# A change to a kernel

A Trainium2 kernel in Tile for eight cores. Each change is traced through the code before it is run; then its result is given, and at the end why.

## The inputs

From the reference program:

~~~python
kernel_name = 'mk_xattn_ffn_d1_seqx_r4_22b2cf'
~~~

The reference program's inputs, by name, type and shape, before any split over the cores:

~~~text
x: bfloat16 [16, 256, 256]
ctx_1024: bfloat16 [16, 120, 256]
L0_xattn_Wq: bfloat16 [256, 256]
L0_xattn_bq: bfloat16 [256]
L0_xattn_Wk: bfloat16 [256, 256]
L0_xattn_bk: bfloat16 [256]
L0_xattn_Wv: bfloat16 [256, 256]
L0_xattn_bv: bfloat16 [256]
L0_ffn_Wr: bfloat16 [8, 256]
L0_ffn_br: bfloat16 [8]
L0_ffn_W1: bfloat16 [8, 1024, 256]
L0_ffn_b1: bfloat16 [8, 1024]
L0_ffn_W2: bfloat16 [8, 256, 1024]
L0_ffn_b2: bfloat16 [8, 256]
L0_ffn_ln_w: bfloat16 [256]
L0_ffn_ln_b: bfloat16 [256]
~~~

## The kernel

This version passes the check below.

~~~python
import concourse.bass as bass
import concourse.tile as tile
from concourse import mybir
from concourse.libnrt import PhysicalAddress, get_dma_mask_from_physical, logical_to_physical_core_id
from concourse.masks import make_identity, make_upper_triangular
BF = mybir.dt.bfloat16
F16 = mybir.dt.float16
F32 = mybir.dt.float32
I32 = mybir.dt.int32
U32 = mybir.dt.uint32
AF = mybir.ActivationFunctionType
ALU = mybir.AluOpType
AX = mybir.AxisListType
PSUM = bass.MemoryType.PSUM
ENG = mybir.EngineType
NT = 4
E = 8
S = 120
NTOK = 512
TB = 256
NB = 4
CHECKED = "counts and offsets of a one-hot matrix over 512 slots"
LNEXP = "natural_log_exp_and_others"
def input_shard_spec():
    eight = ("core_a", "core_b", "hbm")
    return {"x": (eight, None, None), "ctx_1024": (eight, None, None)}
def kernel(tc, ins, outs):
    nc = tc.nc
    pe, act, dve, pool, sp = nc.tensor, nc.scalar, nc.vector, nc.gpsimd, nc.sync
    x = ins["x"][:, :, :].flatten_outer_dims()
    ctx = ins["ctx_1024"][:, :, :].flatten_outer_dims()
    out = outs[0][:, :, :].flatten_outer_dims()
    with tc.tile_pool(name="c", bufs=1) as cp, tc.tile_pool(name="wk", bufs=4) as wk, \
            tc.tile_pool(name="pf", bufs=2, space=PSUM) as pf, \
            tc.tile_pool(name="pj", bufs=1, space=PSUM) as pj, \
            tc.tile_pool(name="p1", bufs=3, space=PSUM) as p1, \
            tc.tile_pool(name="p2", bufs=2, space=PSUM) as p2:
        def T(shape, dt, name):
            return cp.tile(shape, dt, name=name)
        def P(shape, dt=F32, pool=pf, name="pf"):
            return pool.tile(shape, dt, name=name)
        def P1(shape, dt=F32):
            return p1.tile(shape, dt, name="p1")
        def P2(shape, dt=F32):
            return p2.tile(shape, dt, name="p2")
        act.preload_act_table_set(LNEXP)
        hot = T([128, 512], BF, "hot")
        dve.memset(hot[:], 0.5)
        eps = {}
        for j, v in enumerate((1e-5, 1e-12)):
            eps[v] = T([128, 1], F32, f"eps{j}")
            dve.memset(eps[v][:], v)
        def rsqrt(o, i, e):
            act.activation(o, i, AF.Ln, bias=eps[e][:])
            act.activation(o, o, AF.Exp, scale=-0.5)
        ctxT = T([128, 2, 240], BF, "ctxT")
        wvT = T([128, 2, 256], BF, "wvT")
        xT = T([128, 2, 512], BF, "xT")
        w1t = [T([128, 2, 1024], BF, f"w1t{e}") for e in range(E)]
        w2t = [T([128, 8, 256], BF, f"w2t{e}") for e in range(E)]
        xt = T([128, NT, 256], BF, "xt")
        wq = T([128, 2, 256], BF, "wq")
        wkk = T([128, 2, 256], BF, "wkk")
        vecs = T([98, 128], BF, "vecs")
        rows = T([1, 2, 256], BF, "rows")
        lnw = T([128, 256], BF, "lnw")
        lnb = T([128, 256], BF, "lnb")
        bqc = T([128, 2], BF, "bqc")
        act.dma_start(out=wq[:], in_=ins["L0_xattn_Wq"][:, :].rearrange("(c p) d -> p c d", p=128))
        sp.dma_start_transpose(out=ctxT[:], in_=ctx)
        act.dma_start(out=wkk[:], in_=ins["L0_xattn_Wk"][:, :].rearrange("(c p) d -> p c d", p=128))
        sp.dma_start_transpose(out=xT[:], in_=x)
        for b in range(2):
            act.dma_start(out=xt[:, 2 * b:2 * b + 2, :].rearrange("p j d -> p (j d)"), in_=x[256 * b:256 * b + 256, :].rearrange("(p j) d -> p (j d)", j=2))
        sp.dma_start_transpose(out=wvT[:], in_=ins["L0_xattn_Wv"][:, :])
        pool.dma_start(out=bqc[:], in_=ins["L0_xattn_bq"][:].rearrange("(c p) -> p c", p=128))
        idb = T([128, 128], BF, "idb")
        make_identity(nc, idb[:])
        pool.dma_start(out=rows[:, 0, :], in_=ins["L0_xattn_bv"][:].unsqueeze(0))
        pool.dma_start(out=vecs[64:66, :], in_=ins["L0_xattn_bq"][:].rearrange("(c p) -> c p", p=128))
        pool.dma_start(out=vecs[82:98, :], in_=ins["L0_ffn_Wr"][:, :].rearrange("e (c p) -> (e c) p", p=128))
        pool.dma_start(out=vecs[66:82, :], in_=ins["L0_ffn_b2"][:, :].rearrange("e (c p) -> (e c) p", p=128))
        pool.dma_start(out=vecs[0:64, :], in_=ins["L0_ffn_b1"][:, :].rearrange("e (c p) -> (e c) p", p=128))
        pool.dma_start(out=rows[:, 1, 0:8], in_=ins["L0_ffn_br"][:].unsqueeze(0))
        pool.dma_start(out=lnw[:], in_=ins["L0_ffn_ln_w"][:].unsqueeze(0).broadcast_to([128, 256]))
        pool.dma_start(out=lnb[:], in_=ins["L0_ffn_ln_b"][:].unsqueeze(0).broadcast_to([128, 256]))
        for e in range(E):
            sp.dma_start_transpose(out=w1t[e][:], in_=ins["L0_ffn_W1"][e])
            sp.dma_start_transpose(out=w2t[e][:], in_=ins["L0_ffn_W2"][e])
        idh = T([128, 128], F16, "idh")
        make_identity(nc, idh[:])
        ustr = T([128, 128], F16, "ustr")
        make_upper_triangular(nc, ustr[:], val=1.0, diag=False)
        ones = T([128, 128], F16, "ones")
        dve.memset(ones[:], 1.0)
        onesr = T([1, 256], BF, "onesr")
        dve.memset(onesr[:], 1.0)
        zero8 = T([128, 8], F32, "zero8")
        dve.memset(zero8[:], 0.0)
        iota = T([128, 512], F16, "iota")
        pool.iota(iota[:], pattern=[[1, 512]], base=0, channel_multiplier=0, allow_small_or_imprecise_dtypes=True)
        iota8 = T([128, 8], F32, "iota8")
        pool.iota(iota8[:], pattern=[[1, 8]], base=0, channel_multiplier=0, allow_small_or_imprecise_dtypes=True)
        info = T([128, NT, 2, 2], F16, "info")
        for i in range(NT):
            for j in range(2):
                pool.iota(info[:, i, j, 0:1], pattern=[[0, 1]], base=128 * (i % 2), channel_multiplier=1, allow_small_or_imprecise_dtypes=True)
        yr = [T([128, 2, NTOK], BF, f"yr{e}") for e in range(E)]
        xg = [T([128, 2, 512 + TB], BF, f"xg{b}") for b in range(2)]
        yT = [T([128, 2, 512 + TB], BF, f"yT{b}") for b in range(2)]
        for b in range(2):
            pool.memset(xg[b][:, :, 512:], 0.0)
        for e in range(E):
            pool.memset(yr[e][:], 0.0)
        mv1 = T([128, NT, 2], F32, "mv1")
        rstd1 = T([128, NT], F32, "rstd1")
        x1 = T([128, NT, 256], F32, "x1")
        xn = T([128, NT, 256], F16, "xn")
        mv2 = T([128, NT, 2], F32, "mv2")
        rstd2 = T([128, NT], F32, "rstd2")
        nmr2 = T([128, NT], F32, "nmr2")
        sc = T([128, NT, S], F32, "sc")
        nm = T([128, NT], F32, "nm")
        prb = T([128, NT, S], BF, "prb")
        sm = T([128, NT], F32, "sm")
        rs1 = T([128, NT], F32, "rs1")
        pts = T([S, NT, 128], BF, "pts")
        xnT = T([128, NT, 2, 128], F16, "xnT")
        vals = T([128, NT, 8], F32, "vals")
        idx = T([128, NT, 8], U32, "idx")
        eq = T([128, 2, NT, 8], F32, "eq")
        msk = T([128, NT, 8], F16, "msk")
        base = T([128, NT, 8], F32, "base")
        tmp = T([128, 2, NT, 8], F32, "tmp")
        sl = T([128, 2, NT], F32, "sl")
        cnt = T([128, 2, 8], F32, "cnt")
        inc = T([128, 2, 8], F32, "inc")
        off = T([128, 2, 8], F32, "off")
        oh = [[T([128, 512], F16, f"oh{c}{i}") for i in range(NT)] for c in range(2)]
        dist = T([128, 512], F16, "dist")
        one1 = T([128, 1], F32, "one1")
        dve.memset(one1[:], 1.0)
        wqs = T([128, 2], F32, "wqs")
        junk = T([128, 256], BF, "junk")
        wqc = T([128, 2, 256], BF, "wqc")
        at = T([128, 2, 256], BF, "at")
        gk = T([128, 2, 240], BF, "gk")
        uc = T([128, 2], F32, "uc")
        ub = T([128, 2, 128], BF, "ub")
        vp = [T([S, 256], BF, f"vp{b}") for b in range(2)]
        cb = T([128, 240], F32, "cb")
        vcol = T([128, 98], F32, "vcol")
        wrT = T([128, 2, 8], F16, "wrT")
        brh = T([1, 8], F16, "brh")
        meta = T([1, 8, 4], I32, "meta")
        nts = T([1, 8], F32, "nts")
        dd, ex, den = (T([128, NT], F32, n) for n in ("dd", "ex", "den"))
        si = [T([128, NB, 2], F32, f"si{b}") for b in range(2)]
        C = [[T([128, TB], F16, f"C{b}{k}") for k in range(NB)] for b in range(2)]
        cold = pj.tile([128, 512], F32, name="cold")
        def heat(n, w=512):
            for _ in range(n):
                pe.matmul(cold[:, 0:w], lhsT=hot[:, 0:128], rhs=hot[:, 0:w], start=True, stop=True)
        def keys():
            act.activation(junk[:], wq[:, 0, :], AF.Copy, accum_out=wqs[:, 0:1])
            dve.tensor_reduce(out=wqs[:, 1:2], in_=wq[:, 1, :], axis=AX.X, op=ALU.add)
            for c in (1, 0):
                dve.tensor_scalar(out=wqc[:, c, :], in0=wq[:, c, :], scalar1=256.0, scalar2=wqs[:, c:c + 1], op0=ALU.mult, op1=ALU.subtract)
            pa = [P([128, 256]) for c in range(2)]
            for c in range(2):
                for k in (1, 0):
                    pe.matmul(pa[c][:], lhsT=wkk[:, k, c * 128:(c + 1) * 128], rhs=wqc[:, k, :], start=k == 1, stop=k == 0)
                act.mul(at[:, c, :], pa[c][:], 1.0 / 4096)
            ups = P2([128, 2])
            for c in range(2):
                for k in range(2):
                    pe.matmul(ups[:, c:c + 1], lhsT=wkk[:, k, c * 128:(c + 1) * 128], rhs=bqc[:, k:k + 1], start=k == 0, stop=k == 1)
            pg = [P1([128, 240]) for c in range(2)]
            for c in range(2):
                for k in range(2):
                    pe.matmul(pg[c][:], lhsT=at[:, k, c * 128:(c + 1) * 128], rhs=ctxT[:, k, :], start=k == 0, stop=k == 1)
                act.copy(gk[:, c, :], pg[c][:])
            sts = [wk.tile([128, 6], F32, name="st") for i in range(NT)]
            for i in range(2):
                dve.bn_stats(out=sts[i][:], in_=xt[:, i, :])
            dve.tensor_scalar(out=uc[:], in0=ups[:], scalar1=1.0 / 16, scalar2=None, op0=ALU.mult)
            for i in range(2):
                dve.bn_aggr(out=mv1[:, i, :], in_=sts[i][:])
            for c in range(2):
                dve.tensor_scalar(out=ub[:, c, :], in0=ones[:], scalar1=uc[:, c:c + 1], scalar2=None, op0=ALU.mult)
            pc = P2([128, 240])
            for k in range(2):
                pe.matmul(pc[:], lhsT=ub[:, k, :], rhs=ctxT[:, k, :], start=k == 0, stop=k == 1)
            rsqrt(rstd1[:, 0:2], mv1[:, 0:2, 1], 1e-5)
            dve.bn_stats(out=sts[2][:], in_=xt[:, 2, :])
            dve.tensor_copy(cb[:], pc[:])
            dve.bn_stats(out=sts[3][:], in_=xt[:, 3, :])
            for i in range(2, NT):
                dve.bn_aggr(out=mv1[:, i, :], in_=sts[i][:])
            rsqrt(rstd1[:, 2:4], mv1[:, 2:4, 1], 1e-5)
        def pair(b):
            return (2 * b, 2 * b + 1), slice(2 * b, 2 * b + 2)
        def scores(b):
            ti, bs = pair(b)
            ps = (P1 if b == 0 else P)([128, 2, S])
            for j, i in enumerate(ti):
                for k in range(2):
                    pe.matmul(ps[:, j, :], lhsT=xT[:, k, b * 256 + j:(b + 1) * 256:2], rhs=gk[:, k, b * S:(b + 1) * S], start=k == 0, stop=k == 1)
            for j, i in enumerate(ti):
                dve.scalar_tensor_tensor(out=sc[:, i, :], in0=ps[:, j, :], scalar=rstd1[:, i:i + 1], in1=cb[:, b * S:(b + 1) * S], op0=ALU.mult, op1=ALU.add)
            dve.tensor_reduce(out=nm[:, bs], in_=sc[:, bs, :], axis=AX.X, op=ALU.max, negate=True)
        def softmax(b):
            for i in pair(b)[0]:
                act.activation(prb[:, i, :], sc[:, i, :], AF.Exp, bias=nm[:, i:i + 1], accum_out=sm[:, i:i + 1])
        def values(b):
            ps = P1([128, 256])
            for k in range(2):
                pe.matmul(ps[0:S], lhsT=ctxT[:, k, b * S:(b + 1) * S], rhs=wvT[:, k, :], start=k == 0, stop=False)
            pe.matmul(ps[0:S], lhsT=onesr[:, 0:S], rhs=rows[:, 0, :], start=False, stop=True)
            act.copy(vp[b][:], ps[0:S])
        def columns():
            vps = P2([128, 98], BF)
            pe.transpose(vps[:], vecs[:], idb[0:98, 0:98])
            dve.tensor_copy(vcol[:], vps[:])
            for h in range(2):
                dve.tensor_copy(wrT[:, h, :], vcol[:, 82 + h:98:2])
            dve.tensor_copy(brh[:], rows[:, 1, 0:8])
        po = {}
        def attend(b):
            ti, bs = pair(b)
            pt = P([S, 2, 128], BF)
            for j, i in enumerate(ti):
                pe.transpose(pt[:, j, :], prb[:, i, :], idb[:])
            act.copy(pts[:, bs, :], pt[:])
            heat(2)
            po[b] = P1([128, 2, 256])
            for j, i in enumerate(ti):
                pe.matmul(po[b][:, j, :], lhsT=pts[:, i, :], rhs=vp[b][:], start=True, stop=True)
        def residual(b, only=None):
            ti, bs = pair(b)
            if not only:
                dve.reciprocal(rs1[:, bs], sm[:, bs])
            for j, i in enumerate(ti):
                if only == 1 - j:
                    continue
                dve.scalar_tensor_tensor(out=x1[:, i, :], in0=po[b][:, j, :], scalar=rs1[:, i:i + 1], in1=xt[:, i, :], op0=ALU.mult, op1=ALU.add)
        def stats2(b):
            ti, bs = pair(b)
            sts = [wk.tile([128, 6], F32, name="st") for i in ti]
            for j, i in enumerate(ti):
                dve.bn_stats(out=sts[j][:], in_=x1[:, i, :])
            for j, i in enumerate(ti):
                dve.bn_aggr(out=mv2[:, i, :], in_=sts[j][:])
            rsqrt(rstd2[:, bs], mv2[:, bs, 1], 1e-5)
        def normal(b):
            (a, c), bs = pair(b)
            dve.scalar_tensor_tensor(out=nmr2[:, c:c + 1], in0=mv2[:, c, 0:1], scalar=-1.0, in1=rstd2[:, c:c + 1], op0=ALU.mult, op1=ALU.mult)
            dve.tensor_scalar(out=xn[:, a, :], in0=x1[:, a, :], scalar1=mv2[:, a, 0:1], scalar2=rstd2[:, a:a + 1], op0=ALU.subtract, op1=ALU.mult)
            act.activation(xn[:, c, :], x1[:, c, :], AF.Identity, scale=rstd2[:, c:c + 1], bias=nmr2[:, c:c + 1])
        xp, lp, rk = {}, {}, {}
        def turn(b):
            ti, bs = pair(b)
            xp[b] = [P([128, 2, 128], F16) for j in range(2)]
            for j, i in enumerate(ti):
                for k in range(2):
                    pe.transpose(xp[b][j][:, k, :], xn[:, i, k * 128:(k + 1) * 128], idh[:])
            act.copy(xnT[:, ti[1]], xp[b][1][:])
            dve.tensor_copy(xnT[:, ti[0]], xp[b][0][:])
        def logits(b):
            ti, bs = pair(b)
            lp[b] = P2([128, 2, 8])
            for j, i in enumerate(ti):
                for k in range(2):
                    pe.matmul(lp[b][:, j, :], lhsT=xnT[:, i, k, :], rhs=wrT[:, k, :], start=k == 0, stop=False)
                pe.matmul(lp[b][:, j, :], lhsT=ones[0:1, :], rhs=brh[:], start=False, stop=True)
        def top(b):
            ti, bs = pair(b)
            for j, i in enumerate(ti):
                dve.max(out=vals[:, i, :], in_=lp[b][:, j, :])
            for j, i in enumerate(ti):
                dve.max_index(out=idx[:, i, :], in_max=vals[:, i, :], in_values=lp[b][:, j, :])
        def choose(b):
            ti, bs = pair(b)
            for c in range(2):
                dve.tensor_tensor(out=eq[:, c, bs, :], in0=iota8[:].unsqueeze(1).broadcast_to([128, 2, 8]), in1=idx[:, bs, c:c + 1].broadcast_to([128, 2, 8]), op=ALU.is_equal)
            dve.tensor_tensor(out=msk[:, bs, :], in0=eq[:, 0, bs, :], in1=eq[:, 1, bs, :], op=ALU.add)
            rk[b] = P1([128, 3, 8])
            for j, i in enumerate(ti):
                pe.matmul(rk[b][:, 2, :], lhsT=ones[:], rhs=msk[:, i, :], start=j == 0, stop=j == 1)
            pe.matmul(rk[b][:, 0:2, :], lhsT=ustr[:], rhs=msk[:, bs, :], start=True, stop=False)
            pe.matmul(rk[b][:, 1, :], lhsT=ones[:], rhs=msk[:, 2 * b, :], start=False, stop=True)
        def place(b):
            ti, bs = pair(b)
            dve.tensor_copy(cnt[:, b, :], rk[b][:, 2, :])
            yield
            dve.tensor_tensor_scan(out=inc[:, b, :], data0=cnt[:, b, :], data1=zero8[:], initial=0.0, op0=ALU.add, op1=ALU.add)
            yield
            dve.tensor_tensor(out=off[:, b, :], in0=inc[:, b, :], in1=cnt[:, b, :], op=ALU.subtract)
            yield
            dve.tensor_tensor(out=base[:, bs, :], in0=rk[b][:, 0:2, :], in1=off[:, b, :].unsqueeze(1).broadcast_to([128, 2, 8]), op=ALU.add)
            yield
            dve.tensor_tensor(out=tmp[:, :, bs, :], in0=eq[:, :, bs, :], in1=base[:, bs, :].unsqueeze(1).broadcast_to([128, 2, 2, 8]), op=ALU.mult)
            yield
            dve.tensor_reduce(out=sl[:, :, bs], in_=tmp[:, :, bs, :], axis=AX.X, op=ALU.add)
        def onehot(i, c):
            dve.tensor_scalar(out=oh[c][i][:], in0=iota[:], scalar1=sl[:, c, i:i + 1], scalar2=None, op0=ALU.is_equal)
        gp = {}
        def onehot_act(i, c):
            act.activation(dist[:], iota[:], AF.Abs, scale=-1.0, bias=sl[:, c, i:i + 1])
            act.activation(oh[c][i][:], dist[:], AF.Relu, scale=-1.0, bias=one1[:])
        def gather(b, j, cs=(0, 1)):
            if j == 0 and 0 in cs:
                gp[b] = [(P1 if b == 0 else P)([128, 512]) for k in range(2)]
            i = 2 * b + j
            for c in cs:
                for k in range(2):
                    pe.matmul(gp[b][k][:], lhsT=xn[:, i, k * 128:(k + 1) * 128], rhs=oh[c][i][:], start=j + c == 0, stop=j + c == 2)
        def words(part):
            if part == 0:
                dve.tensor_tensor(out=nts[:], in0=cnt[0:1, 0, :], in1=cnt[0:1, 1, :], op=ALU.add)
                dve.tensor_copy(meta[:, :, 2:4], off[0:1, :, :].rearrange("o b e -> o e b"))
                dve.tensor_scalar(out=meta[:, :, 1], in0=nts[:], scalar1=1.0, scalar2=None, op0=ALU.max)
                return
            dve.tensor_copy(meta[:, :, 0], cnt[0:1, 0, :])
        def loads(q, ap, bounds):
            _, vals = nc.values_load_multi_w_load_instructions(ap, engines=[q.engine], min_val=0, max_val=512, skip_runtime_bounds_check_because=CHECKED)
            return [nc.s_assert_within(v, lo, hi, skip_runtime_bounds_check_because=CHECKED) for v, (lo, hi) in zip(vals, bounds)]
        def sized(q, n, e):
            rg = q.shape_register(e)
            q.move_shape([rg], [[(1, n), (1, 1), (1, 1), (1, 1)]])
            return rg
        rp, ra = [], []
        def sizes(q):
            return loads(q, meta[0:1, :, 1], [(1, NTOK)] * E)
        def widen(q, ns, lst):
            lst.extend(sized(q, n, e) for e, n in enumerate(ns))
        def slots(b, spp, blocks):
            for bk in blocks:
                for z, (i, c) in enumerate((i, c) for i in (2 * b, 2 * b + 1) for c in range(2)):
                    pe.matmul(spp[:, bk, :], lhsT=oh[c][i][:, bk * 128:(bk + 1) * 128], rhs=info[:, i, c, :], start=z == 0, stop=z == 3)
            if blocks[-1] == NB - 1:
                dve.tensor_copy(si[b][:], spp[:])
        def combiner(b):
            for bk in range(NB):
                dve.tensor_scalar(out=C[b][bk][:], in0=iota[:, 0:TB], scalar1=si[b][:, bk, 0:1], scalar2=si[b][:, bk, 1:2], op0=ALU.is_equal, op1=ALU.mult)
        class Unit:
            def __init__(self, e):
                self.e = e
                n0, nt, o0, o1 = loads(dve, meta[0:1, e, :], [(0, TB), (1, NTOK), (0, 512), (0, 512)])
                self.n0, self.o0, self.o1 = n0, o0, o1
                self.rd = sized(dve, nt, e)
                if e < 5:
                    self.pn0, _, self.po0, self.po1 = loads(pool, meta[0:1, e, :], [(0, TB), (1, NTOK), (0, 512), (0, 512)])
                self.h = wk.tile([128, 8, NTOK], BF, name="h", bufs=3)
                self.xe = wk.tile([128, 2, NTOK], BF, name="xe", bufs=4)
            def fill(self, b):
                if b == 0:
                    dve.tensor_copy(self.xe[:, :, 0:TB], xg[0][:, :, bass.ds(self.o0, TB)])
                else:
                    dve.tensor_copy(self.xe[:, :, bass.ds(self.n0, TB)], xg[1][:, :, bass.ds(self.o1, TB)])
            def first(self, f):
                e = self.e
                o = p1.tile([128, NTOK], F32, name="p1")
                for k in range(2):
                    pe.matmul(o[:].shape_from_register(rp[e]), lhsT=w1t[e][:, k, f * 128:(f + 1) * 128], rhs=self.xe[:, k, :].shape_from_register(rp[e]), start=k == 0, stop=k == 1)
                act.activation(self.h[:, f, :].shape_from_register(ra[e]), o[:].shape_from_register(ra[e]), AF.Gelu, bias=vcol[:, e * 8 + f:e * 8 + f + 1])
            def second(self, f):
                e = self.e
                if f == 0:
                    pl, nme = (pf, "pf") if e % 2 == 0 else (p2, "p2")
                    self.ps2 = [pl.tile([128, NTOK], F32, name=nme) for h in range(2)]
                for h in range(2):
                    pe.matmul(self.ps2[h][:].shape_from_register(rp[e]), lhsT=w2t[e][:, f, h * 128:(h + 1) * 128], rhs=self.h[:, f, :].shape_from_register(rp[e]), start=f == 0, stop=f == 7)
                if f < 7:
                    return
                if e == E - 1:
                    act.activation(yr[e][:, 0, :].shape_from_register(ra[e]), self.ps2[0][:].shape_from_register(ra[e]), AF.Identity, bias=vcol[:, 66 + e * 2:67 + e * 2])
                for h in range(1 if e == E - 1 else 0, 2):
                    dve.tensor_scalar(out=yr[e][:, h, :].shape_from_register(self.rd), in0=self.ps2[h][:].shape_from_register(self.rd), scalar1=vcol[:, 66 + e * 2 + h:67 + e * 2 + h], scalar2=None, op0=ALU.add)
                if e == 5:
                    dve.memset(every[0][:, 0, 0:2], 0.0)
                if e < 5:
                    pool.tensor_copy(yT[0][:, :, bass.ds(self.po0, TB)], yr[e][:, :, 0:TB])
                    pool.tensor_copy(yT[1][:, :, bass.ds(self.po1, TB)], yr[e][:, :, bass.ds(self.pn0, TB)])
                else:
                    dve.tensor_copy(yT[0][:, :, bass.ds(self.o0, TB)], yr[e][:, :, 0:TB])
                    dve.tensor_copy(yT[1][:, :, bass.ds(self.o1, TB)], yr[e][:, :, bass.ds(self.n0, TB)])
        fin = T([128, NT, 256], BF, "fin")
        every = [T([128, 8, 256], BF, f"every{i}") for i in range(NT)]
        with tc.manual_schedule(engines={ENG.PE, ENG.Activation, ENG.DVE}):
            warm = T([128, 1], F32, "warm")
            heat(7)
            keys()
            heat(1)
            scores(0)
            values(0)
            softmax(0)
            scores(1)
            values(1)
            columns()
            heat(1)
            attend(0)
            softmax(1)
            attend(1)
            residual(0)
            stats2(0)
            residual(1, 0)
            normal(0)
            residual(1, 1)
            heat(6)
            turn(0)
            logits(0)
            stats2(1)
            top(0)
            heat(4)
            choose(0)
            normal(1)
            p0, q0 = place(0), place(1)
            for _ in range(4):
                next(p0)
            heat(3)
            turn(1)
            logits(1)
            next(p0)
            next(p0, None)
            onehot(0, 0)
            onehot_act(1, 0)
            top(1)
            gather(0, 0, (0,))
            choose(1)
            dve.tensor_tensor(out=dd[:], in0=vals[:, :, 1], in1=vals[:, :, 0], op=ALU.subtract)
            act.activation(ex[:], dd[:], AF.Exp)
            act.activation(warm[:], ex[:, 0:1], AF.Gelu)
            onehot(0, 1)
            for z, _ in enumerate(q0):
                if z == 1:
                    onehot(1, 1)
                if z == 2:
                    words(0)
                if z == 4:
                    words(1)
            gather(0, 0, (1,))
            gather(0, 1)
            npe = sizes(pe)
            widen(act, sizes(act), ra)
            (head,) = loads(act, meta[0:1, 0, 0:1], [(0, TB)])
            for k in range(2):
                act.copy(xg[0][:, k, 0:512], gp[0][k][:])
            for i in (2, 3):
                for c in range(2):
                    onehot(i, c)
            u = Unit(0)
            gather(1, 0)
            gather(1, 1)
            widen(pe, npe, rp)
            u.fill(0)
            dve.tensor_scalar(out=den[:], in0=ex[:], scalar1=1.0, scalar2=None, op0=ALU.add)
            dve.reciprocal(den[:], den[:])
            dve.tensor_copy(info[:, :, 0, 1], den[:])
            dve.tensor_tensor(out=info[:, :, 1, 1], in0=ex[:], in1=den[:], op=ALU.mult)
            dve.tensor_copy(u.xe[:, 0, bass.ds(u.n0, TB)], gp[1][0][:, 0:TB])
            act.copy(u.xe[:, 1, bass.ds(head, TB)], gp[1][1][:, 0:TB])
            for k in range(2):
                (act.copy if k == 0 else dve.tensor_copy)(xg[1][:, k, 0:512], gp[1][k][:])
            for i in range(NT):
                pool.tensor_tensor(out=x1[:, i, :], in0=x1[:, i, :], in1=lnb[:], op=ALU.add)
            slots(0, P2([128, NB, 2]), range(NB))
            units = [u]
            def prepare():
                n = Unit(len(units))
                for b in range(2):
                    n.fill(b)
                units.append(n)
            prepare()
            LAG = 3
            steps = [(e, f) for e in range(E) for f in range(8)]
            for t, (e, f) in enumerate(steps):
                units[e].first(f)
                if t >= LAG:
                    ep, fp = steps[t - LAG]
                    units[ep].second(fp)
                if e == 0:
                    if f < 3:
                        heat(1, 224)
                    if f == 7:
                        spt = pj.tile([128, NB, 2], F32, name="cold")
                if f == (1 if e == 0 else 4) and len(units) < E:
                    prepare()
                if f in (2, 3, 4, 5) and e == 1:
                    slots(1, spt, [f - 2])
                if f == 7 and e in (1, 2):
                    combiner(e - 1)
            for e, f in steps[-LAG:]:
                units[e].second(f)
            act.activation(warm[:], units[-1].h[:, 7, 0:1], AF.Sqrt, scale=0.0, bias=eps[1e-5][:])
            y = [T([128, NB, 256], BF, f"y{b}") for b in range(2)]
            zs = [P([128, 256]) for i in range(2)]
            for i in range(2):
                pe.matmul(zs[i][:], lhsT=idh[:], rhs=xn[:, i, :], start=True, stop=False)
            yp = {(b, q): (P1 if b == 0 else P2)([128, 2, 2, 128], BF) for b in range(2) for q in range(2)}
            for b in range(2):
                for bk in range(NB):
                    for h in range(2):
                        pe.transpose(yp[b, bk // 2][:, bk % 2, h, :], yT[b][:, h, bk * 128:(bk + 1) * 128], idb[:])
            for b in range(2):
                for q in range(2):
                    (act.copy if b == 1 else dve.tensor_copy)(y[b][:, 2 * q:2 * q + 2, :], yp[b, q][:].rearrange("p z a b -> p z (a b)"))
            for i in range(NT):
                b, j = divmod(i, 2)
                if i > 1:
                    zs.append(P1([128, 256]))
                    pe.matmul(zs[i][:], lhsT=idh[:], rhs=xn[:, i, :], start=True, stop=False)
                for bk in range(NB):
                    pe.matmul(zs[i][:], lhsT=C[b][bk][:, j * 128:(j + 1) * 128], rhs=y[b][:, bk, :], start=False, stop=bk == NB - 1)
            mv = [T([128, 2], F32, f"mv3{i}") for i in range(NT)]
            rs = [T([128, 1], F32, f"rs3{i}") for i in range(NT)]
            w = [T([128, 256], F32, f"w{i}") for i in range(NT)]
            def z(i):
                return zs[i][:]
            sums = T([128, NT, 2], F32, "sums")
            zsb = T([128, 2, 256], F32, "zsb")
            nmean = T([128, NT], F32, "nmean")
            def total(i):
                act.activation(zsb[:, i % 2, :], z(i), AF.Identity, accum_out=sums[:, i, 0:1])
            def centre(i):
                dve.tensor_scalar(out=nmean[:, i:i + 1], in0=sums[:, i, 0:1], scalar1=-1.0 / 256, scalar2=None, op0=ALU.mult)
            def spread(i):
                act.activation(junk[:], zsb[:, i % 2, :], AF.Square, bias=nmean[:, i:i + 1], accum_out=sums[:, i, 1:2])
                act.activation(rs[i][:], sums[:, i, 1:2], AF.Sqrt, scale=1.0 / 256, bias=eps[1e-12][:])
            def stats(i):
                st = wk.tile([128, 6], F32, name="st")
                dve.bn_stats(out=st[:], in_=z(i))
                dve.bn_aggr(out=mv[i][:], in_=st[:])
                act.activation(rs[i][:], mv[i][:, 1:2], AF.Sqrt, bias=eps[1e-12][:])
            def scale(i):
                src, mean, op = (z(i), mv[i][:, 0:1], ALU.subtract) if i < 2 else (zsb[:, i % 2, :], nmean[:, i:i + 1], ALU.add)
                dve.scalar_tensor_tensor(out=w[i][:], in0=src, scalar=mean, in1=lnw[:], op0=op, op1=ALU.mult)
            def final(i):
                dve.reciprocal(rs[i][:], rs[i][:])
                dve.scalar_tensor_tensor(out=fin[:, i, :], in0=w[i][:], scalar=rs[i][:], in1=x1[:, i, :], op0=ALU.mult, op1=ALU.add)
            stats(0)
            scale(0)
            total(2)
            final(0)
            total(3)
            stats(1)
            centre(2)
            scale(1)
            spread(2)
            final(1)
            centre(3)
            scale(2)
            spread(3)
            final(2)
            scale(3)
            final(3)
        outv = out.rearrange("(r h p j) d -> h j p r d", r=8, h=2, j=2)
        with tc.collective(replica_groups=[list(range(8))], shared_outs=[t[:] for t in every], sems=NT) as cc:
            for i in range(NT):
                h, j = divmod(i, 2)
                for arm in tc.SwitchCoreId([ENG.Pool, ENG.SP], n=256):
                    rank, nid = arm.logical % 8, arm.node_id_4 & 1
                    phys = [logical_to_physical_core_id(arm.logical - rank + r, nid, trn_type="TRN2") for r in range(8)]
                    masks = [get_dma_mask_from_physical(phys[r], phys[0]) for r in range(8)]
                    if rank:
                        pa = PhysicalAddress.from_phys(phys[0])
                        cc.remote_dma(every[i][:, rank, :], fin[:, i, :], remote_sem=cc.sems[i], pid=pa.pnc, routing_id=pa.rid, dma_engine_mask=masks[rank])
                    else:
                        cc.wait_entry_barrier(synchronizes=[every[i][:]])
                        cc.wait_inc(cc.sems[i], sum(m.bit_count() for m in masks[1:]), acquire=[every[i][:]])
                        sp.dma_start(out=outv[h, j, :, 1:], in_=every[i][:, 1:, :])
                        sp.dma_start(out=outv[h, j, :, 0], in_=fin[:, i, :])
~~~

## The check

Each version is built for the chip and then run in the instruction-level simulator with its race detector on. The run must end, and the outputs must be finite and agree with the reference within bounds. A version can fail by a data race, a semaphore race, a deadlock, NaN or inf, wrong values, a read of memory that it has not written, or a refusal by the build. The simulator fills memory that was never written with NaN and refuses most reads of bytes that still belong to an earlier tile. Tile gives a tile its slot at its first write; tiles of one tag take their slots in the order in which the code first writes them, while other ready work may be reordered; a deadlock over slots is found when the kernel is built.

## Change 1, to the kernel above

~~~diff
--- before.py
+++ after.py
@@ -330,6 +330,9 @@
             q.move_shape([rg], [[(1, n), (1, 1), (1, 1), (1, 1)]])
             return rg
         rp, ra = [], []
+        def placed(q):
+            n0, _, o0, o1 = loads(q, meta[0:1, E - 1, :], [(0, TB), (1, NTOK), (0, 512), (0, 512)])
+            return [(o0, 0), (o1, n0)]
         def sizes(q):
             return loads(q, meta[0:1, :, 1], [(1, NTOK)] * E)
         def widen(q, ns, lst):
@@ -343,6 +346,7 @@
         def combiner(b):
             for bk in range(NB):
                 dve.tensor_scalar(out=C[b][bk][:], in0=iota[:, 0:TB], scalar1=si[b][:, bk, 0:1], scalar2=si[b][:, bk, 1:2], op0=ALU.is_equal, op1=ALU.mult)
+        lastp = []
         class Unit:
             def __init__(self, e):
                 self.e = e
@@ -368,14 +372,24 @@
                 e = self.e
                 if f == 0:
                     pl, nme = (pf, "pf") if e % 2 == 0 else (p2, "p2")
-                    self.ps2 = [pl.tile([128, NTOK], F32, name=nme) for h in range(2)]
+                    self.ps2 = lastp if e == E - 1 else [pl.tile([128, NTOK], F32, name=nme) for h in range(2)]
                 for h in range(2):
                     pe.matmul(self.ps2[h][:].shape_from_register(rp[e]), lhsT=w2t[e][:, f, h * 128:(h + 1) * 128], rhs=self.h[:, f, :].shape_from_register(rp[e]), start=f == 0, stop=f == 7)
                 if f < 7:
                     return
                 if e == E - 1:
-                    act.activation(yr[e][:, 0, :].shape_from_register(ra[e]), self.ps2[0][:].shape_from_register(ra[e]), AF.Identity, bias=vcol[:, 66 + e * 2:67 + e * 2])
-                for h in range(1 if e == E - 1 else 0, 2):
+                    for b in range(2):
+                        for h, q in ((0, act), (1, dve)):
+                            o, n = (tail[q] if q is act else [(self.o0, 0), (self.o1, self.n0)])[b]
+                            dst = yT[b][:, h, bass.ds(o, TB)]
+                            src = self.ps2[h][:, bass.ds(n, TB)]
+                            bias = vcol[:, 66 + e * 2 + h:67 + e * 2 + h]
+                            if q is act:
+                                act.activation(dst, src, AF.Identity, bias=bias)
+                            else:
+                                dve.tensor_scalar(out=dst, in0=src, scalar1=bias, scalar2=None, op0=ALU.add)
+                    return
+                for h in range(2):
                     dve.tensor_scalar(out=yr[e][:, h, :].shape_from_register(self.rd), in0=self.ps2[h][:].shape_from_register(self.rd), scalar1=vcol[:, 66 + e * 2 + h:67 + e * 2 + h], scalar2=None, op0=ALU.add)
                 if e == 5:
                     dve.memset(every[0][:, 0, 0:2], 0.0)
@@ -385,6 +399,10 @@
                 else:
                     dve.tensor_copy(yT[0][:, :, bass.ds(self.o0, TB)], yr[e][:, :, 0:TB])
                     dve.tensor_copy(yT[1][:, :, bass.ds(self.o1, TB)], yr[e][:, :, bass.ds(self.n0, TB)])
+                if e == E - 3:
+                    for h in range(2):
+                        lastp.append(P2([128, NTOK]))
+                        dve.memset(lastp[h][:], 0.0)
         fin = T([128, NT, 256], BF, "fin")
         every = [T([128, 8, 256], BF, f"every{i}") for i in range(NT)]
         with tc.manual_schedule(engines={ENG.PE, ENG.Activation, ENG.DVE}):
@@ -443,9 +461,10 @@
             gather(0, 1)
             npe = sizes(pe)
             widen(act, sizes(act), ra)
-            (head,) = loads(act, meta[0:1, 0, 0:1], [(0, TB)])
             for k in range(2):
                 act.copy(xg[0][:, k, 0:512], gp[0][k][:])
+            (head,) = loads(act, meta[0:1, 0, 0:1], [(0, TB)])
+            tail = {act: placed(act)}
             for i in (2, 3):
                 for c in range(2):
                     onehot(i, c)
~~~

### Trace

1. The hunks in order.
 - `placed(q)`: new helper that loads n0, nt, o0, o1 of expert 7 from `meta[0:1, 7, :]` on queue q, and returns `[(o0, 0), (o1, n0)]`.
 - `lastp = []`: a list for two PSUM tiles.
 - `second`, f == 0: expert 7 takes `lastp` in place of two new "p2" tiles.
 - `second`, f == 7: expert 7 goes from `ps2` straight into `yT[b][:, h, ...]`, h 0 on ScalarE and h 1 on VectorE. `yr[7]` is no longer written there.
 - After expert 5's evacuation: two `P2([128, NTOK])` tiles, each memset to 0 by `dve`.
 - Main body: the load of `head` moves behind the two `act.copy` into `xg[0]`, and `tail = {act: placed(act)}` is added.

2. Names. Does `second` see `lastp` and `tail` when it runs? `lastp` is bound before the class. `tail` is bound in the enclosing function before `u = Unit(0)`, and is read only at expert 7, f = 7. The list receives its two entries in `second(7)` of expert 5, at t = 5*8+7+3 = 50. `self.ps2 = lastp` happens for (7, 0) at t = 59. Both names are bound in time.

3. The moved read. Are all four words of `meta` written before `placed(act)`? `words(0)` runs at z == 2, after the third step of `place(1)` wrote `off[:, 1]`; it writes words 2:4 and word 1. `off[:, 0]` came earlier, through `p0`. `words(1)` writes word 0 at z == 4 with `meta[:, :, 0], cnt[0:1, 0, :]`. Both stand in the text before `npe = sizes(pe)`, so ScalarE's load has a tracked dependency on VectorE's writes, and `meta` is never rewritten. `head` has its first use at `act.copy(u.xe[:, 1, bass.ds(head, TB)]`, well after its new place. The read is covered.

4. Bounds of the register offsets. Is there an access past a row or a bank? `yT` has 512 + 256 = 768 columns; o at most 512 gives an end at 768. In PSUM, n0 is at most 256 and the width is 256, so the end is 512 fp32 columns, or 256*4 + 1024 = 2048 bytes: exactly one bank. The offsets are whole fp32 elements, as the Trainium skill on SBUF asks of an operand's start. ScalarE and VectorE may both read PSUM, and the output is SBUF bf16, so the 4-byte rule for PSUM writes does not arise. The bias is a [128, 1] column of `vcol`, in fp32. No bound is crossed.

5. Bytes read but not produced by a matmul. The matmuls cover nt columns: `self.ps2[h][:].shape_from_register(rp[e])`. With, say, n0 = 70 and nt = 130, the b = 0 read takes columns 0..255 and the b = 1 read takes 70..325; columns 130..325 come from no matmul. Who wrote them? `dve.memset(lastp[h][:], 0.0)` covers all 512. Does `start=f == 0` at expert 7 destroy those zeros? The Trainium skill page on PSUM states that `first_mm` clears only the has_written bits over the bank, and that bytes not written keep their old data, readable by VectorE and ScalarE. Matmuls f = 1..7 use the same register width, so they accumulate only where f = 0 set the bits. Columns 130..511 remain 0, and 0 + bias is finite.

6. Slots. Tag "p2" has two slots. First writes in order near the end: expert 5's pair, the two `lastp` tiles, then `yp[1, 0]` and `yp[1, 1]`. Expert 6 uses "pf", since 6 % 2 == 0. Could the memset wait on something behind itself? Expert 5's pair is read only by the two `dve.tensor_scalar` lines above it on the same queue, and written by matmuls already issued at t = 50. PE's matmul at (7, 0) waits for the memset, which waits for nothing later on PE. Between them VectorE has only expert 6's evacuation, whose matmuls precede (7, 0) on PE; `prepare()` for expert 7 ran at t = 44. The `yp[1, ...]` transposes need `lastp` released, by the ScalarE and VectorE reads emitted before them. No cycle appears.

7. Order of PSUM accesses. Could two engines meet in one bank? `lastp[0]` is read by ScalarE only and `lastp[1]` by VectorE only; these are two tiles of 2 KiB, so two banks. The memset and the matmuls share a tile, and Tile orders the write after the write. The final reads follow the f = 7 matmul by dependency.

8. Order on `yT`. Expert 6's VectorE copy writes both h over 256 columns from o, which spills into expert 7's slots. Then ScalarE overwrites h 0. Is that write-after-write across engines ordered? Both are accesses of one tile traced in program order, and a register offset ranges over the whole row of that h, so the overlap is seen. The code already relied on ordering from `pool` (e < 5) to `dve` (e = 5). For h 0 and h 1 the bytes are disjoint: rows 0..767 and 768..1535 of the partition. If the tracker merged them, it would only add waits in text order. The transposes that read `yT` follow in the text and wait on both engines.

9. Values. Expert 7 in batch 0 owns slots o0..o0+n0-1, with o0 + n0 = 512; columns 0..n0-1 of the bank hold them. Batch 1 owns o1..511 and takes bank columns from n0. The surplus lands in columns 512..767, which the transposes (`bk * 128` up to 511) never read. Rounding to bf16 happens once, as it did through `yr`. When expert 7 has no token in one batch, o = 512 and only padding is written. The indices agree.

10. ScalarE neighbours. After the four direct reads comes `act.activation(warm[:], units[-1].h[:, 7, 0:1], AF.Sqrt, ...)`. Identity stands before it, beside Gelu, as the removed line did; the skill names copy and identity as filler in every set. The registers added on ScalarE are the four loaded words, with o0, o1 and n0 held to the end. The allocator's limit is not in the printed lines; ScalarE had eight sizes and `head` before, while VectorE holds several units' loads at once. `yr[7]` keeps its `pool.memset` and has no reader left, which is harmless.

11. Weighing. No fault was followed to a failure. The riskiest new access is the fixed-width read of `self.ps2[h][:, bass.ds(n, TB)]` past nt columns, and `dve.memset(lastp[h][:], 0.0)` closes it, provided the zeros survive the first matmul, as the PSUM rules say. The cross-engine overwrite of `yT` comes next, closed by tile tracking. Residual doubt lies in register pressure on ScalarE. The forecast is a pass.

Verdict before the run: it passes the check (chance of passing: 82 in 100).

### Result

The version passed the check.

## Why change 1 passed

A near version read memory that it had not written, or went out of bounds:

~~~text
concourse.bass_interp.WorkerFailure: Worker process crashed during simulation: 1 (exit code 1), 2 (exit code 1), 3 (exit code 1), 4 (exit code 1), 5 (exit code 1), 6 (exit code 1), 7 (exit code 1), 8 (exit code 1)
Worker 1 raised RuntimeError: Attempt to read data for psum tensor p2_1284 (id: 107) accessed memory that's potentially conflicting with
- p2_306 (line 45, id: 2)
(The other workers' errors are in this exception's `raised`, and on stderr.)
~~~

From that version to this one:

~~~diff
--- before.py
+++ after.py
@@ -347,4 +347,5 @@
             for bk in range(NB):
                 dve.tensor_scalar(out=C[b][bk][:], in0=iota[:, 0:TB], scalar1=si[b][:, bk, 0:1], scalar2=si[b][:, bk, 1:2], op0=ALU.is_equal, op1=ALU.mult)
+        lastp = []
         class Unit:
             def __init__(self, e):
@@ -372,5 +373,5 @@
                 if f == 0:
                     pl, nme = (pf, "pf") if e % 2 == 0 else (p2, "p2")
-                    self.ps2 = [pl.tile([128, NTOK], F32, name=nme) for h in range(2)]
+                    self.ps2 = lastp if e == E - 1 else [pl.tile([128, NTOK], F32, name=nme) for h in range(2)]
                 for h in range(2):
                     pe.matmul(self.ps2[h][:].shape_from_register(rp[e]), lhsT=w2t[e][:, f, h * 128:(h + 1) * 128], rhs=self.h[:, f, :].shape_from_register(rp[e]), start=f == 0, stop=f == 7)
@@ -399,11 +400,13 @@
                     dve.tensor_copy(yT[0][:, :, bass.ds(self.o0, TB)], yr[e][:, :, 0:TB])
                     dve.tensor_copy(yT[1][:, :, bass.ds(self.o1, TB)], yr[e][:, :, bass.ds(self.n0, TB)])
+                if e == E - 3:
+                    for h in range(2):
+                        lastp.append(P2([128, NTOK]))
+                        dve.memset(lastp[h][:], 0.0)
         fin = T([128, NT, 256], BF, "fin")
         every = [T([128, 8, 256], BF, f"every{i}") for i in range(NT)]
         with tc.manual_schedule(engines={ENG.PE, ENG.Activation, ENG.DVE}):
             warm = T([128, 1], F32, "warm")
-            for _ in range(2):
-                pe.matmul(P2([128, 512])[:], lhsT=hot[:, 0:128], rhs=hot[:], start=True, stop=True)
-            heat(5)
+            heat(7)
             keys()
             heat(1)
~~~

The easiest place to break is the new read `src = self.ps2[h][:, bass.ds(n, TB)]`. Its width is fixed at 256 columns, while the matmuls into the same tile are cut to nt columns by `shape_from_register(rp[e])`. Whenever n + 256 exceeds nt, the read takes columns that no matmul of expert 7 wrote.

`dve.memset(lastp[h][:], 0.0)` writes all 512 columns of both tiles first. The Trainium skill's PSUM page says a `first_mm` matmul clears only the has_written bits and leaves unwritten bytes as they were, so the zeros survive `start=f == 0` and the read is finite. Those columns land only in slots of `yT` at 512 or beyond, which the transposes never read.

The near version had no `lastp`. Expert 7 took fresh tiles from `pl.tile([128, NTOK], F32, name=nme)` with no memset. Its message reports a read of `p2_1284` that met bytes of `p2_306`, an earlier "p2" tile. `p2_1284` is expert 7's `ps2`: every other read of a "p2" tile takes only columns that were written into that tile. The two early full-width matmuls into `P2([128, 512])` did not help: they wrote other tiles of the tag, and the simulator counts such bytes as the earlier tile's. That ownership rule comes from the stated check and the message.

On a chip. No chip run of this version is shown, and a pass in the simulator leaves that open.

The trace in hindsight. The forecast was right. Step 5 decided it: the memset covers all 512 columns, and the skill's PSUM rule keeps the zeros under the first matmul. Step 6 supports it, since the early claim of both "p2" slots closes no cycle.

Step 9 holds: its range 512..767 is an outer bound. In each batch the surplus starts at 512; with n0 = 70, o0 is 442, so the 256-wide write covers 442..697 and its surplus is 512..697. The transposes stop at 511.

The result settles step 10's doubt about registers on ScalarE, which rested on an unprinted limit, and step 8's reliance on tile tracking for `yT`, as far as the simulator's run goes.

To carry over. When a fixed-width read replaces a register-sized one on a PSUM tile, check that the same tile, not an earlier tile of its tag, is written over the full width before the read, and that the later `start` matmul leaves those bytes in place.
